# A change to a kernel

A Trainium2 kernel in raw Bass. Each change is traced through the code before it is run; then its result is given, and at the end why.

## The inputs

The reference program's inputs, by name, type and shape:

~~~text
L0_attn_x: float32 [4, 4096, 512]
L0_attn_w_in: float32 [1024, 512]
L0_attn_b_in: float32 [1024]
L0_attn_w_dt: float32 [512, 512]
L0_attn_b_dt: float32 [512]
L0_attn_A_log: float32 [512, 16]
L0_attn_w_B: float32 [16, 512]
L0_attn_b_B: float32 [16]
L0_attn_w_C: float32 [16, 512]
L0_attn_b_C: float32 [16]
L0_attn_D: float32 [512]
L0_attn_w_out: float32 [512, 512]
L0_attn_b_out: float32 [512]
L0_attn_gamma: float32 [512]
L0_attn_beta: float32 [512]
L0_ffn_Win: float32 [512, 64]
L0_ffn_bin_: float32 [64]
L0_ffn_W1: float32 [64, 16]
L0_ffn_b1: float32 [64, 16]
L0_ffn_W2: float32 [64, 16]
L0_ffn_b2: float32 [64]
L0_ffn_Wout: float32 [64, 512]
L0_ffn_bout: float32 [512]
L0_c: float32 [4, 512]
L0_wmod: float32 [512, 3072]
~~~

## The kernel

This version passes the check below. Parts that the changes do not touch are left out, as marked.

~~~python
def build_program(nc, ap, B, L, D, N, M, INNER):
    import concourse.bass as bass
# ... lines 3 to 9 stand in the diff
    T = 512
    TB = T // P
    KD = D // P
    NC = L // T
    NCH = B * NC
    U = N * KD
    J = INNER // 2
    EPS = 1e-5
    Q = 16
    FIRST = 4
    V_RING, DEC_RING, HS_RING, PR_RING, C_RING = 2, 6, 6, 5, 3
# ... lines 21 to 29 stand in the diff
    for name, count, size in PIECES:
        BEGIN[name] = TOTAL
        TOTAL += count * size
    def piece(name, n, done):
        return int((BEGIN[name] + n * LENGTH[name] + done) * U / TOTAL)
    def made(name, n):
        if name in ("dt", "z"):
            return made(name + "0", n) if n < 2 else made(name + "2", n - 2)
        return piece(name, n, LENGTH[name])
# ... lines 39 to 41 left out
    with ctx:
        def sb(name, shape, dt=f32):
            return ctx.enter_context(nc.sbuf_tensor(name, shape, dt))
# ... lines 45 to 62 stand in the diff
        neg_a = sb("neg_a", [P, KD, N])
        w1 = sb("w1", [P, J])
        b1 = sb("b1", [P, J])
        w2 = sb("w2", [P, J])
        b2 = sb("b2", [P, 1])
# ... lines 68 to 71 left out
        gs = sb("gain_shift", [P, 2, D])
        wout_g = sb("wout_g", [P, D])
        h_t = sb("h_t", [P, 2, KD, T])
        xn = sb("xn", [P, TB, D])
# ... lines 76 to 85 stand in the diff
        tmp = sb("tmp", [P, TB, D])
        gm = sb("gm", [P, T])
        state = sb("state", [P, U])
# ... lines 89 to 96 left out
        decay = work[:, at_dec:at_hs].rearrange("p (r t) -> p r t", r=DEC_RING)
        hs = work[:, at_hs:at_pr].rearrange("p (r t) -> p r t", r=HS_RING)
        pr = work[:, at_pr:].rearrange("p (r t) -> p r t", r=PR_RING)
# ... lines 100 to 131 stand in the diff
        x_loaded, xb_loaded, c_loaded, par_stored = (
            [ctx.enter_context(nc.semaphore(f"{n}_{m}")) for m in range(count)]
            for n, count in (("x_loaded", TB), ("xb_loaded", TB), ("c_loaded", C_RING), ("par_stored", 2)))
        def at(name, k, n):
            return (k + FIRST) * COUNT[name] + n if k < NCH else (NCH + FIRST) * COUNT[name]
# ... lines 137 to 151 left out
        def _(sp):
            count_up(sp, "SP")
            def load(dst, src):
                sp.dma_start(dst, src).then_inc(S["w_loaded"], Q)
# ... lines 156 to 159 left out
            sp.dma_start(c_t[:, :, :], ap["c_t"]).then_inc(S["c_exp"], Q)
            for n, part in enumerate((0, 1, 3, 4)):
                sp.dma_start(wm4[:, :, n * D:(n + 1) * D],
                             ap["wmod"][:, part * D:(part + 1) * D].rearrange("(k p) n -> p k n", p=P)
# ... lines 164 to 218 stand in the diff
                if n >= C_RING:
                    sp.wait_ge(S["prod_done"], at("prod_done", k, (n - C_RING) * KD + KD))
                else:
                    sp.wait_ge(S["prod_done"], at("prod_done", k - 1, (N + n - C_RING) * KD + KD))
                sp.dma_start(c_bc[:, (k * N + n) % C_RING, :], c_d[k % 2, n:n + 1, :].to_broadcast([P, T])
                             ).then_inc(c_loaded[(k * N + n) % C_RING], Q)
            def step(s, has_s, has_f, has_b, has_c):
                f, b, c = s + 1, s - 1, s - 2
                for i in range(U):
# ... lines 228 to 233 left out
                    if has_c and i in range(10, 10 + TB):
                        sp.wait_ge(S["out_done"], at("out_done", c, i - 9))
                        sp.dma_start(ap["out"][c * T + (i - 10) * P:c * T + (i - 9) * P, :], x1[:, i - 10, :]
                                     ).then_inc(S["stored"], Q)
# ... lines 238 to 244 stand in the diff
                        sp.wait_ge(S["cb_done"], at("cb_done", f, 1))
                        sp.wait_ge(S["prod_done"], at("prod_done", f - 2, U))
                        sp.dma_start(c_d[f % 2], cb_t[0:N, :]).then_inc(S["c_stored"], Q)
                    if has_s and s % NC == 0 and i == 40:
# ... lines 249 to 251 left out
                    if f + 1 < NCH and i == 60:
                        sp.wait_ge(S["ut_ps"], at("ut_ps", f, TB))
                        load_x(f + 1)
            steps(step)
            sp.wait_ge(S["stored"], at("stored", NCH - 1, TB * Q))
# ... lines 257 to 272 stand in the diff
                    gp.wait_ge(c_loaded[(s * N + n) % C_RING], ((s * N + n) // C_RING + 1) * Q)
                gp.wait_ge(S["scan_done"], at("scan_done", s, i + 1))
                gp.wait_ge(S["y_added"], at("y_added", s, r + 1 - PR_RING))
                gp.tensor_tensor(pr[:, (s * PRODS + r) % PR_RING, :], hs[:, (s * U + i) % HS_RING, :],
                                 c_bc[:, (s * N + n) % C_RING, :], ALU.mult).then_inc(S["prod_done"], 1)
            def dense(s, has_s, has_f, has_b, has_c):
# ... lines 279 to 293 left out
                for m in range(KD):
                    if has_f:
# ... lines 296 to 300 left out
                        if m == 0:
                            gp.wait_ge(S["x2_ps"], at("x2_ps", b, KD))
                            gp.wait_ge(S["xt_ps"], at("xt_ps", f, KD))
                            gp.wait_ge(S["xs_done"], at("xs_done", f, KD))
                        gp.wait_ge(S["dt_done"], at("dt_done", f, m + 1))
# ... lines 306 to 315 stand in the diff
                for i in range(U):
                    if has_s:
                        product(s, i)
                    beside.until(i)
            steps(step)
        @blk.tensor
        def _(pe):
            count_up(pe, "PE")
# ... lines 324 to 330 stand in the diff
                for k in range(KD):
                    last = mm(dn[0][:, m * B:(m + 1) * B], wm4[:, k, m * P:(m + 1) * P], c_t[:, k, :],
                              start=(k == 0), stop=(k == KD - 1))
            last.then_inc(S["mods_ps"], 1)
            pe.wait_ge(S["mods_done"], 1)
            pe.wait_ge(S["wmg_loaded"], 2 * Q)
            for g in range(B):
                pe.wait_ge(S["c_rep_done"], g + 1)
                pe.wait_ge(S["gate_done"], 2 * g)
                for n in range(2):
                    for k in range(KD):
                        last = mm(dn[n][:, :], c_rep[:, k, :], wmg[:, k, n * D:(n + 1) * D], start=(k == 0),
                                  stop=(k == KD - 1))
                last.then_inc(S["gates_ps"], 1)
# ... lines 345 to 352 stand in the diff
                    pe.wait_ge(S["v_done"], at("v_done", s, (n + 1) * TB))
                pe.wait_ge(S["scan_done"], at("scan_done", s, i - 1))
                for tb in range(TB):
                    last = turn(b_ps[:, i % 2, tb * P:(tb + 1) * P], v[:, n % V_RING, tb, j * P:(j + 1) * P])
# ... lines 357 to 363 stand in the diff
                last.then_inc(S["y_added"], 1)
            def add_unit(s, i):
# ... lines 366 to 371 left out
            def dense(s, has_s, has_f, has_b, has_c):
                f, b, c = s + 1, s - 1, s - 2
                if has_c:
# ... lines 375 to 381 stand in the diff
                if has_b:
                    for j in range(KD):
# ... lines 384 to 410 stand in the diff
                        yield piece("pre", tb, 0)
                        to = dn[1 - tb % 2]
                        if tb < 2:
                            pe.wait_ge(S["yzt_done"], at("yzt_done", b, tb + 3))
# ... lines 415 to 426 stand in the diff
                                      stop=(k == KD - 1))
                            if k == KD - 1:
                                last.then_inc(S["pre_ps"], 1)
                if has_f:
                    for j in range(KD):
# ... lines 432 to 438 left out
                        for tb in range(TB):
                            last = turn(dn[1 - j % 2][:, tb * P:(tb + 1) * P], xn[:, tb, j * P:(j + 1) * P])
                        last.then_inc(S["xt_ps"], 1)
                    for m in range(KD):
                        for k in range(KD):
# ... lines 444 to 448 left out
                            last = mm(dn[1 - m % 2][:, :], w_in[:, k, m * P:(m + 1) * P], h_t[:, f % 2, k, :],
# ... lines 450 to 452 left out
                if has_b:
                    for j in range(KD):
# ... lines 455 to 461 left out
                        for tb in range(TB):
                            last = turn(dn[1 - j % 2][:, tb * P:(tb + 1) * P], xn[:, tb, j * P:(j + 1) * P])
                        last.then_inc(S["x2_ps"], 1)
                if has_f:
                    for k in range(KD):
                        yield piece("cb", 0, k)
# ... lines 468 to 474 stand in the diff
                        to = dn[(0, 1, 1, 0)[m]]
                        for k in range(KD):
                            yield piece("dt0", m, k) if m < 2 else piece("dt2", m - 2, k)
# ... lines 478 to 485 left out
                            last = mm(to[:, :], w_dt[:, k, m * P:(m + 1) * P], xs_t[:, k, :], start=(k == 0),
# ... lines 487 to 489 left out
                        if m == 1:
                            yield piece("bt", 0, 0)
                            pe.wait_ge(S["vabs_done"], at("vabs_done", f, 1))
                            for tb in range(TB):
# ... lines 494 to 514 stand in the diff
                        pe.wait_ge(S["u_done"], at("u_done", f, KD))
                        if tb < 2:
                            pe.wait_ge(S["zmax_done"], at("zmax_done", s, tb + 1))
                        else:
                            pe.wait_ge(S["ut_done"], at("ut_done", f, tb - 1))
                        for j in range(KD):
# ... lines 521 to 536 stand in the diff
                            last.then_inc(S["s_ps"], 1)
            def step(s, has_s, has_f, has_b, has_c):
                f, b = s + 1, s - 1
                beside = Beside(dense(s, has_s, has_f, has_b, has_c))
# ... lines 541 to 556 left out
        def _(act):
            count_up(act, "ACT")
            A = nc.scalar.activation
            nc.scalar.preload_act_table_set("natural_log_exp_and_others")
            act.wait_ge(S["c_exp"], Q)
            A(c_tmp[:, :, :], c_t[:, :, :], ACT.Exp, scale=-1.0).then_inc(S["c_exp"], 1)
            act.wait_ge(S["w_loaded"], Q * N_WEIGHTS)
            A(neg_a[:, :, :], neg_a[:, :, :], ACT.Exp).then_inc(S["neg_done"], 1)
# ... lines 565 to 571 stand in the diff
                    act.wait_ge(S["dt_done"], at("dt_done", s, KD))
                act.wait_ge(S["scan_done"], at("scan_done", s, i + 1 - DEC_RING))
                A(decay[:, (s * U + i) % DEC_RING, :], dt_t[:, s % 2, j, :], ACT.Exp, scale=neg_a[:, j, n:n + 1]
                  ).then_inc(S["dec_done"], 1)
# ... lines 576 to 586 left out
            def dense(s, has_s, has_f, has_b, has_c):
# ... lines 588 to 611 left out
                if has_s:
                    for j in range(KD):
# ... lines 614 to 616 left out
                        A(pr[:, (s * PRODS + SKIP_AT + j) % PR_RING, :], xs_t[:, j, :], ACT.Copy,
                          scale=d_skip[:, j:j + 1]).then_inc(S["skip_done"], 1)
                if has_f:
                    for tb in range(TB):
                        yield 11 + tb // 2
                        if tb == 0:
                            act.wait_ge(S["nmrx_done"], at("nmrx_done", f, 1))
                        A(xn[:, tb, :], xn[:, tb, :], ACT.Identity, scale=norm[:, 0, tb, 9:10],
                          bias=norm[:, 0, tb, 8:9]).then_inc(S["xn_done"], 1)
                def deviation(tb):
                    yield made("pre", tb) + 2
                    act.wait_ge(S["mvp_done"], at("mvp_done", b, tb + 1))
                    A(norm[:, 1, tb, 8:9], norm[:, 1, tb, 7:8], ACT.Ln, bias=eps[:, :]).then_inc(S["lnp_done"], 1)
                    act.wait_ge(S["lnp_done"], at("lnp_done", b, tb + 1))
                    A(norm[:, 1, tb, 9:10], norm[:, 1, tb, 8:9], ACT.Exp, scale=-0.5
# ... lines 632 to 636 left out
                def second(part):
# ... lines 638 to 644 left out
                    for tb in range(2 * part, 2 * part + 2):
                        yield 30 + part
                        if tb == 0:
                            act.wait_ge(S["nmr2_done"], at("nmr2_done", b, 1))
                            act.wait_ge(S["xt_ps"], at("xt_ps", f, KD))
                        A(xn[:, tb, :], x1[:, tb, :], ACT.Identity, scale=norm[:, 2, tb, 9:10],
                          bias=norm[:, 2, tb, 8:9]).then_inc(S["xn2_done"], 1)
                if has_b:
                    for tb in range(TB - 1):
                        yield from deviation(tb)
                if has_f:
                    for j in range(KD):
                        yield made("xt", j)
                        act.wait_ge(S["xt_ps"], at("xt_ps", f, j + 1))
                        modulate(h_t[:, f % 2, j, :], dn[1 - j % 2][:, :], f // NC, KD + j, j, "h_done")
# ... lines 660 to 676 left out
                if has_f:
# ... lines 678 to 681 left out
                    for m in range(KD):
# ... lines 683 to 687 left out
                        A(tmp[:, m, :], tmp[:, m, :], ACT.Ln, bias=1.0).then_inc(S["ldt_done"], 1)
                        if m == 1:
                            yield made("bt", 0)
                            act.wait_ge(S["bt_ps"], at("bt_ps", f, 1))
# ... lines 692 to 710 stand in the diff
                f = s + 1
                beside = Beside(dense(s, has_s, has_f, has_b, has_c))
                for i in range(U):
                    if i + AHEAD < U:
# ... lines 715 to 722 left out
                    elif has_f:
                        input_of(f, (i + V_AHEAD) // TB - N, (i + V_AHEAD) % TB)
            steps(step)
        @blk.vector
        def _(dve):
# ... lines 728 to 735 stand in the diff
            V.reciprocal(c_tmp[:, :, :], c_tmp[:, :, :]).then_inc(S["c_rcp"], 1)
            dve.wait_ge(S["c_rcp"], 1)
            V.tensor_tensor(c_t[:, :, :], c_t[:, :, :], c_tmp[:, :, :], ALU.mult).then_inc(S["silu_c"], 1)
            dve.wait_ge(S["mods_ps"], 1)
            for n, plus in enumerate((0.0, 1.0, 0.0, 1.0)):
                last = V.tensor_scalar(mod[:, n * KD:(n + 1) * KD, :],
                                       dn[0][:, n * KD * B:(n + 1) * KD * B].rearrange("p (m b) -> p m b", b=B),
                                       plus, None, ALU.add)
            last.then_inc(S["mods_done"], 1)
            dve.wait_ge(S["w_loaded"], Q * N_WEIGHTS)
            dve.wait_ge(S["neg_done"], 1)
            V.tensor_scalar(neg_a[:, :, :], neg_a[:, :, :], -1.0, None, ALU.mult)
# ... lines 748 to 767 stand in the diff
                V.tensor_copy(c_rep[:, :, :], c_t[:, :, g:g + 1].to_broadcast([P, KD, P])
                              ).then_inc(S["c_rep_done"], 1)
                dve.wait_ge(S["gates_ps"], g + 1)
# ... lines 771 to 777 stand in the diff
                    dve.wait_ge(S["sign_done"], g * 6 + 3 * n + 2)
                    V.tensor_tensor(gate, sign, dn[n][:, :], ALU.mult).then_inc(S["sign_done"], 1)
                    dve.wait_ge(S["sign_done"], g * 6 + 3 * n + 3)
# ... lines 781 to 796 stand in the diff
                if before >= 0:
                    dve.wait_ge(S["prod_done"], at("prod_done", s, before + 1))
                else:
                    dve.wait_ge(S["prod_done"], at("prod_done", s - 1, U + before + 1))
# ... lines 801 to 814 left out
            def moments(n, tb, src, k, st, mv):
                V.bn_stats(norm[:, n, tb, 0:6], src).then_inc(S[st], 1)
                dve.wait_ge(S[st], at(st, k, tb + 1))
                V.bn_aggr(norm[:, n, tb, 6:8], norm[:, n, tb, 0:6]).then_inc(S[mv], 1)
            def dense(s, has_s, has_f, has_b, has_c):
                f, b, c = s + 1, s - 1, s - 2
# ... lines 821 to 835 stand in the diff
                        dve.wait_ge(x_loaded[tb], (f + 1) * Q)
                        moments(0, tb, xn[:, tb, :], f, "stx_done", "mvx_done")
# ... lines 838 to 869 left out
                if has_f:
                    for m in range(KD):
                        yield made("dt", m)
# ... lines 873 to 897 stand in the diff
                for i in range(U):
                    if has_s:
# ... lines 900 to 906 left out
def kernel(L0_attn_x, L0_attn_w_in, L0_attn_b_in, L0_attn_w_dt, L0_attn_b_dt, L0_attn_A_log, L0_attn_w_B,
# ... lines 908 to 914 left out
    B, L, D = L0_attn_x.shape
    N = L0_attn_A_log.shape[1]
    M, INNER = L0_ffn_W1.shape
    P = 128
    a = np.asarray
    columns = lambda v: a(v).reshape(-1, P).T
    arrays = {
        "x": a(L0_attn_x).reshape(B * L, D),
# ... lines 923 to 931 stand in the diff
    }
    arrays = {n: np.ascontiguousarray(v) for n, v in arrays.items()}
# ... lines 934 to 940 left out
~~~

## The check

Each version is built for the chip and then run in the instruction-level simulator with its race detector on. The run must end, and the outputs must be finite and agree with the reference within bounds. A version can fail by a data race, a semaphore race, a deadlock, NaN or inf, wrong values, a read of memory that it has not written, or a refusal by the build. The simulator fills memory that was never written with NaN and refuses most reads of bytes that still belong to an earlier tile. The race detector takes semaphore waits and drains, with what follows from them, as order. Queue order serves between TensorE's matmuls and transposes, except in the row-tile case below; on another engine it does not order a compute instruction's write after an earlier compute instruction's read, whatever the distance. It also counts as data races, when nothing orders them, two engines on one PSUM bank and 32-partition quadrant, reads included; two matmuls from different row tiles of one tiling mode into one bank and quadrant; and two Pool instructions in which different Q7 cores both read or both write the same 16 partitions, the cores being counted from each operand's start partition. A wait on an engine's compute instruction covers its earlier compute instructions. Most reads of SBUF or PSUM bytes last written under another tensor's name are refused, padding included.

## Change 1, to the kernel above

~~~diff
--- before.py
+++ after.py
@@ -3,7 +3,6 @@
     from concourse import mybir
     from contextlib import ExitStack
     f32 = mybir.dt.float32
-    f32r = mybir.dt.float32r
     ALU = mybir.AluOpType
     ACT = mybir.ActivationFunctionType
     P = 128
@@ -21,9 +20,9 @@
     LAG = 3
     SKIP_AT = 8
     PRODS = U + KD
-    PIECES = (("g", 1, 8), ("yz", KD, 0.5), ("out", TB, 1.25), ("pre", TB, 4.75), ("xt", KD, 0.5), ("xs", KD, 4),
-              ("x2", KD, 0.5), ("cb", 1, 4), ("dt0", 2, 4), ("bt", 1, 0.5), ("dt2", 2, 4), ("z0", 2, 4.25),
-              ("ut", TB, 0.5), ("z2", 2, 4.25), ("s", 1, 4))
+    PIECES = (("g", 1, 8), ("yz", KD, 0.5), ("out", TB, 1), ("pre", TB, 5), ("xt", KD, 0.5), ("xs", KD, 4),
+              ("x2", KD, 0.5), ("cb", 1, 4), ("dt0", 2, 4), ("bt", 1, 0.5), ("dt2", 2, 4), ("z0", 2, 4),
+              ("ut", TB, 0.5), ("z2", 2, 4), ("s", 1, 4))
     LENGTH = {name: size for name, _, size in PIECES}
     BEGIN = {}
     TOTAL = 0
@@ -45,18 +44,18 @@
         def pb(name, shape):
             return ctx.enter_context(nc.psum_tensor(name, shape, f32))
         par_d = nc.dram_tensor("par_d", (B, P, 3 * D), f32).ap()
-        bias_d = nc.dram_tensor("bias_d", (B, 2, D), f32).ap()
         c_d = nc.dram_tensor("c_d", (2, N, T), f32).ap()
         w_in = sb("w_in_t", [P, KD, 2 * D])
         w_dt = sb("w_dt_t", [P, KD, D])
         w_out = sb("w_out_t", [P, KD, D])
-        w_cb = sb("w_cb_t", [P, KD, 2 * N])
+        w_cb = sb("w_cb_t", [P, KD, P])
         win2 = sb("win2", [P, KD, 2 * M])
         w2_dg = sb("w2_dg", [P, J, P])
         ident = sb("ident", [P, P])
-        bias_rows = sb("bias_rows", [32, D], f32r)
-        sel = sb("sel", [32, 3, P], f32r)
+        b_out = sb("b_out_col", [P, KD])
+        b_out_t = sb("b_out_t", [P, KD, P])
         b_in = sb("b_in_col", [P, KD])
+        b_z = sb("b_z_col", [P, KD])
         b_dt = sb("b_dt_col", [P, KD])
         d_skip = sb("d_skip_col", [P, KD])
         b_cb = sb("b_cb_col", [2 * N, 1])
@@ -76,10 +75,11 @@
         u_t = xn[:, :, :].rearrange("p a b -> p (a b)").rearrange("p (k t) -> p k t", k=KD)
         xs_t = sb("xs_t", [P, KD, T])
         dt_t = sb("dt_t", [P, 2, KD, T])
+        y_sb = dt_t[:, :, :, :].rearrange("p c k t -> p c (k t)").rearrange("p c (b d) -> p c b d", b=TB)
         u_td = sb("u_td", [P, 2, TB, D])
         cb_t = sb("cb_t", [2 * N, T])
         b_td = sb("b_td", [P, 2, TB, N])
-        sz = sb("sz", [P, TB, D])
+        sz_t = sb("sz_t", [P, KD, T])
         proj = sb("proj", [P, KD, T])
         yz_t = h2_t = proj
         x1 = sb("x1", [P, TB, D])
@@ -100,32 +100,29 @@
         wm4 = work[:, 0:KD * 4 * D].rearrange("p (k n) -> p k n", k=KD)
         wmg = work[:, 0:KD * 2 * D].rearrange("p (k n) -> p k n", k=KD)
         row = lambda n: work[:, (2 * KD + n) * D:(2 * KD + n + 1) * D]
-        gamma_b, beta_b, wout_b, bout_b, sign, gate_a, gate_b = (row(n) for n in range(7))
+        gamma_b, beta_b, wout_b, sign, gate_a, gate_b = (row(n) for n in range(6))
         c_rep = row(7).rearrange("p (k n) -> p k n", k=KD)
         stage = [work[:, (4 * KD + 3 * n) * D:(4 * KD + 3 * n + 3) * D] for n in range(2)]
-        f_sel = x1[0:32, 0, 0:3 * P].rearrange("p (w c) -> p w c", w=3)
-        raw = [x1[0:1, 1, :], x1[0:1, 2, :], x1[0:1, 3, :]]
-        split = xs_t[0:1, :, :]
         y_ps = pb("y_ps", [P, TB, D])
         b_ps = pb("b_ps", [P, 2, T])
         dn = [pb("dense0", [P, T]), pb("dense1", [P, T])]
-        N_WEIGHTS = 4 + 5 * 2 + 7
-        once = """w_loaded b2_loaded wm_loaded wmg_loaded rows_loaded const_zeroed const_masks sel_copied
-        neg_done scal_done w2dg_done c_exp c_one c_rcp silu_c mods_ps mods_done c_rep_done gates_ps sign_done
-        gate_done par_made hi_done lo_done brows_loaded gs_loaded wg_loaded""".split()
+        N_WEIGHTS = 11 + 5 * 2
+        once = """w_loaded b2_loaded wm_loaded wmg_loaded rows_zeroed rows_loaded const_zeroed const_masks
+        neg_done scal_done w2top_done w2dg_done bout_done c_exp c_one c_rcp silu_c mods_ps mods_done c_rep_done gates_ps sign_done
+        gate_done par_made gs_loaded wg_loaded""".split()
         PER = {
             "SP": dict(stored=TB * Q, c_stored=Q),
-            "Pool": dict(prod_done=U, xsh_done=TB, x1_done=TB, dt_done=KD, u_done=KD, sz_done=TB),
+            "Pool": dict(prod_done=U, xsh_done=TB, x1_done=TB, dt_done=KD, u_done=KD, sz_done=KD),
             "PE": dict(b_made=U, y_added=PRODS, s_ps=1, g_used=J, yz_ps=KD, out_ps=TB, pre_ps=TB, xt_ps=KD, xs_ps=KD,
-                       cb_ps=1, bt_ps=1, x2_ps=KD, dt_ps=KD, z_ps=TB, ut_ps=TB),
+                       cb_ps=1, bt_ps=1, x2_ps=KD, dt_ps=KD, z_ps=KD, ut_ps=TB),
             "ACT": dict(dec_done=U, v_done=N * TB, rel_done=J, gm_done=1, lnp_done=TB, rstdp_done=TB,
                         lnx_done=1, rstdx_done=1, ln2_done=1, rstd2_done=1, t2_done=TB, xn_done=TB,
                         xn2_done=TB, skip_done=KD, h_done=KD, xs_done=KD, cb_done=1,
-                        bt_done=1, h2_done=KD, edt_done=KD, ldt_done=KD, ez_done=TB, lz_done=TB,
-                        sig_done=TB),
-            "DVE": dict(scan_done=U, state_done=U, nmrx_done=1, nmr2_done=1, yzt_done=KD, ut_done=TB, gated=TB, out_done=TB, stp_done=TB, mvp_done=TB, t1_done=TB, stx_done=TB,
+                        bt_done=1, h2_done=KD, edt_done=KD, ldt_done=KD, ez_done=KD, lz_done=KD,
+                        sig_done=KD),
+            "DVE": dict(scan_done=U, state_done=U, nmrx_done=1, nmr2_done=1, yzt_done=KD, ut_done=TB, y_copied=TB, out_done=TB, stp_done=TB, mvp_done=TB, t1_done=TB, stx_done=TB,
                         mvx_done=TB, st2_done=TB, mv2_done=TB,
-                        vpos_done=KD, vabs_done=KD, zc_done=TB, zmax_done=TB),
+                        vpos_done=KD, vabs_done=KD, zc_done=KD, zmax_done=KD),
         }
         COUNT = {n: c for names in PER.values() for n, c in names.items()}
         S = {n: ctx.enter_context(nc.semaphore(n)) for n in once + list(COUNT)}
@@ -164,55 +161,48 @@
                              ).then_inc(S["wm_loaded"], Q)
             load_x(0)
             load(w_in[:, :, :], ap["w_in_t"].rearrange("(k p) n -> p k n", p=P))
-            load(w_cb[:, :, :], ap["w_cb_t"].rearrange("(k p) n -> p k n", p=P))
+            sp.wait_ge(S["const_zeroed"], 2)
+            load(w_cb[:, :, 0:2 * N], ap["w_cb_t"].rearrange("(k p) n -> p k n", p=P))
             load(w_dt[:, :, :], ap["w_dt_t"].rearrange("(k p) n -> p k n", p=P))
             load(b_in[:, :], ap["b_in_c"])
+            load(b_z[:, :], ap["b_z_c"])
             load(b_dt[:, :], ap["b_dt_c"])
             load(d_skip[:, :], ap["D_c"])
             load(b_cb[:, :], ap["b_cb"].rearrange("(p a) -> p a", a=1))
             load(neg_a[:, :, :], ap["A_log_c"])
             load(w_out[:, :, :], ap["w_out_t"].rearrange("(k p) n -> p k n", p=P))
-            for n, src in enumerate(("b_out", "b_z")):
-                load(raw[n], ap[src].rearrange("(a n) -> a n", a=1))
+            load(b_out[:, :], ap["b_out_c"])
             for h in range(2):
                 load(win2[:, :, h * M:(h + 1) * M], ap["Win"].rearrange("(k p) n -> p k n", p=P))
                 load(bin2[h * M:(h + 1) * M, :], ap["bin"].rearrange("(p a) -> p a", a=1))
                 for dst, src in ((w1, "W1"), (b1, "b1"), (w2, "W2")):
                     load(dst[h * M:(h + 1) * M, :], ap[src][:, h * J:(h + 1) * J])
-            sp.wait_ge(S["const_zeroed"], 4)
+            sp.wait_ge(S["const_masks"], 2)
             sp.dma_start(b2[0:M, :], ap["b2"].rearrange("(p a) -> p a", a=1)).then_inc(S["b2_loaded"], Q)
             sp.wait_ge(S["mods_ps"], 1)
             for n, part in enumerate((2, 5)):
                 sp.dma_start(wmg[:, :, n * D:(n + 1) * D],
                              ap["wmod"][:, part * D:(part + 1) * D].rearrange("(k p) n -> p k n", p=P)
                              ).then_inc(S["wmg_loaded"], Q)
-            for dst, src in ((gamma_b, "gamma"), (beta_b, "beta"), (bout_b, "bout")):
+            for dst, src in ((gamma_b, "gamma"), (beta_b, "beta")):
                 sp.dma_start(dst, ap[src].rearrange("(a n) -> a n", a=1).to_broadcast([P, D])
                              ).then_inc(S["rows_loaded"], Q)
-            for h in range(2):
-                sp.dma_start(wout_b[h * M:(h + 1) * M, :], ap["Wout"]).then_inc(S["rows_loaded"], Q)
-            sp.wait_ge(S["lo_done"], 2)
-            for n in range(4):
-                sp.dma_start(bias_rows[n:n + 1, :].bitcast(f32), split[:, n, :]).then_inc(S["brows_loaded"], Q)
+            sp.wait_ge(S["rows_zeroed"], 1)
+            sp.dma_start(wout_b[0:M, :], ap["Wout"]).then_inc(S["rows_loaded"], Q)
+            sp.dma_start(wout_b[M:M + 1, :], ap["bout"].rearrange("(a n) -> a n", a=1)).then_inc(S["rows_loaded"], Q)
             for g in range(B):
                 sp.wait_ge(S["par_made"], 3 * (g + 1))
                 sp.dma_start(par_d[g], stage[g % 2]).then_inc(par_stored[g % 2], Q)
-                if g == 0:
-                    sp.wait_ge(S["brows_loaded"], 4 * Q)
-                sp.wait_ge(S["lo_done"], 3 + g)
-                sp.dma_start(bias_d[g:g + 1], split[:, 2 * (g % 2):2 * (g % 2) + 2, :]
-                             ).then_inc(par_stored[g % 2], Q)
             def load_gain(k):
                 if k == 0:
                     for p in range(min(B, 2)):
-                        sp.wait_ge(par_stored[p], (B + 1 - p) // 2 * 2 * Q)
+                        sp.wait_ge(par_stored[p], (B + 1 - p) // 2 * Q)
                 sp.wait_ge(S["x1_done"], at("x1_done", k, 0))
                 sp.dma_start(gs[:, :, :], par_d[k // NC, :, 0:2 * D].rearrange("p (a n) -> p a n", a=2)
                              ).then_inc(S["gs_loaded"], Q)
             def load_wout(k):
                 sp.wait_ge(S["out_ps"], at("out_ps", k, 0))
                 sp.dma_start(wout_g[:, :], par_d[k // NC, :, 2 * D:3 * D]).then_inc(S["wg_loaded"], Q)
-                sp.dma_start(bias_rows[4:6, :].bitcast(f32), bias_d[k // NC]).then_inc(S["wg_loaded"], Q)
             def spread_c(k, n):
                 if n == 0:
                     sp.wait_ge(S["c_stored"], at("c_stored", k, Q))
@@ -238,7 +228,6 @@
                     if has_b and i in range(13, 13 + TB):
                         if i == 13:
                             sp.wait_ge(S["stored"], at("stored", c, TB * Q))
-                            sp.wait_ge(S["lo_done"], 2 + B)
                         sp.dma_start(x1[:, i - 13, :], ap["x"][b * T + (i - 13) * P:b * T + (i - 12) * P, :]
                                      ).then_inc(xb_loaded[i - 13], Q)
                     if has_f and i == made("cb", 0) + 2:
@@ -257,16 +246,16 @@
         @blk.gpsimd
         def _(gp):
             count_up(gp, "Pool")
-            for t, val in ((ident[:, :], 0.0), (f_sel, 0.0), (bias_rows[:, :].bitcast(f32), 0.0), (b2[:, :], 0.0)):
+            for t, val in ((ident[:, :], 0.0), (w_cb[:, :, :], 0.0), (w2_dg[:, :, :], 0.0), (b2[:, :], 0.0)):
                 gp.memset(t, val).then_inc(S["const_zeroed"], 1)
             gp.wait_ge(S["const_zeroed"], 4)
             def select(view, base, pattern):
                 gp.affine_select(out=view, in_=view, compare_op=ALU.not_equal, fill=1.0, base=base, pattern=pattern,
                                  channel_multiplier=1).then_inc(S["const_masks"], 1)
             select(ident[:, :], 0, [[-1, P]])
-            select(f_sel, 0, [[-2, 3], [0, P]])
-            gp.wait_ge(S["const_masks"], 2)
-            select(f_sel, -1, [[-2, 3], [0, P]])
+            select(b2[:, :], -M, [[0, 1]])
+            gp.wait_ge(S["mods_done"], 1)
+            gp.memset(wout_b, 0.0).then_inc(S["rows_zeroed"], 1)
             def product(s, i):
                 n, j, r = i // KD, i % KD, prod_of(i)
                 if j == 0:
@@ -306,10 +295,10 @@
                         gp.tensor_tensor(u_t[:, m, :], dt_t[:, f % 2, m, :], xs_t[:, m, :], ALU.mult
                                          ).then_inc(S["u_done"], 1)
                 if has_s:
-                    for tb in range(TB):
-                        yield min(made("z", tb) + 3, U - 1)
-                        gp.wait_ge(S["sig_done"], at("sig_done", s, tb + 1))
-                        gp.tensor_tensor(sz[:, tb, :], sz[:, tb, :], tmp[:, tb, :], ALU.mult
+                    for m in range(KD):
+                        yield min(made("z", m) + 3, U - 1)
+                        gp.wait_ge(S["sig_done"], at("sig_done", s, m + 1))
+                        gp.tensor_tensor(sz_t[:, m, :], sz_t[:, m, :], tmp[:, m, :], ALU.mult
                                          ).then_inc(S["sz_done"], 1)
             def step(s, has_s, has_f, has_b, has_c):
                 beside = Beside(dense(s, has_s, has_f, has_b, has_c))
@@ -324,7 +313,7 @@
             mm = nc.tensor.matmul
             def turn(dst, src):
                 return nc.tensor.transpose(dst, src, ident[:, :])
-            pe.wait_ge(S["const_masks"], 3)
+            pe.wait_ge(S["const_masks"], 1)
             pe.wait_ge(S["silu_c"], 1)
             pe.wait_ge(S["wm_loaded"], Q * 4)
             for m in range(4 * KD):
@@ -345,8 +334,7 @@
             pe.wait_ge(S["gate_done"], 2 * B)
             pe.wait_ge(S["w_loaded"], Q * N_WEIGHTS)
             pe.wait_ge(S["w2dg_done"], 1)
-            pe.wait_ge(S["sel_copied"], 1)
-            pe.wait_ge(S["brows_loaded"], 4 * Q)
+            pe.wait_ge(S["bout_done"], 1)
             def turn_v(s, i):
                 n, j = i // KD, i % KD
                 if j == 0:
@@ -357,7 +345,7 @@
                 last.then_inc(S["b_made"], 1)
             def add_y(s, r, j):
                 if r == 0:
-                    pe.wait_ge(S["gated"], at("gated", s - 1, TB))
+                    pe.wait_ge(S["y_copied"], at("y_copied", s - 1, TB))
                 for tb in range(TB):
                     last = mm(y_ps[:, tb, j * P:(j + 1) * P], pr[:, (s * PRODS + r) % PR_RING, tb * P:(tb + 1) * P],
                               ident[:, :], is_transpose=True, start=(r == 0), stop=(r == PRODS - 1))
@@ -375,7 +363,7 @@
                     for j in range(J):
                         yield piece("g", 0, j)
                         if j == 0:
-                            pe.wait_ge(S["zmax_done"], at("zmax_done", b, TB))
+                            pe.wait_ge(S["zmax_done"], at("zmax_done", b, KD))
                         pe.wait_ge(S["rel_done"], at("rel_done", c, j + 1))
                         mm(dn[0][:, :], w2_dg[:, j, :], tmp[:, j % TB, :], start=(j == 0), stop=(j == J - 1)
                            ).then_inc(S["g_used"], 1)
@@ -384,27 +372,26 @@
                         yield piece("yz", j, 0)
                         if j == 0:
                             pe.wait_ge(S["rel_done"], at("rel_done", c, J))
-                            pe.wait_ge(S["zmax_done"], at("zmax_done", b, TB))
-                            pe.wait_ge(S["gated"], at("gated", b, TB))
+                            pe.wait_ge(S["zmax_done"], at("zmax_done", b, KD))
+                            pe.wait_ge(S["y_copied"], at("y_copied", b, TB))
                         if j == 1:
                             pe.wait_ge(S["gm_done"], at("gm_done", c, 1))
                         if j >= 2:
                             pe.wait_ge(S["yzt_done"], at("yzt_done", b, j - 1))
                         for tb in range(TB):
-                            last = turn(dn[1 - j % 2][:, tb * P:(tb + 1) * P], sz[:, tb, j * P:(j + 1) * P])
+                            last = turn(dn[1 - j % 2][:, tb * P:(tb + 1) * P], y_sb[:, b % 2, tb, j * P:(j + 1) * P])
                         last.then_inc(S["yz_ps"], 1)
                 if has_c:
                     for tb in range(TB):
                         yield piece("out", tb, 0)
                         if tb == 0:
                             pe.wait_ge(S["gm_done"], at("gm_done", c, 1))
-                            pe.wait_ge(S["wg_loaded"], (c // NC + 1) * 2 * Q)
+                            pe.wait_ge(S["wg_loaded"], (c // NC + 1) * Q)
                         if tb < 2:
                             pe.wait_ge(S["yzt_done"], at("yzt_done", b, tb + 3))
                         else:
                             pe.wait_ge(S["out_done"], at("out_done", c, tb - 1))
-                        mm(dn[1 - tb % 2][:, :], sel[:, 2, :], bias_rows[:, :], start=True, stop=False)
-                        mm(dn[1 - tb % 2][:, :], gm[:, tb * P:(tb + 1) * P], wout_g[:, :], start=False, stop=True
+                        mm(dn[1 - tb % 2][:, :], gm[:, tb * P:(tb + 1) * P], wout_g[:, :], start=True, stop=True
                            ).then_inc(S["out_ps"], 1)
                 if has_b:
                     for tb in range(TB):
@@ -415,12 +402,14 @@
                             pe.wait_ge(S["out_done"], at("out_done", c, tb + 3))
                         else:
                             pe.wait_ge(S["t1_done"], at("t1_done", b, tb - 1))
-                        mm(to[:, :], sel[:, 0, :], bias_rows[:, :], start=True, stop=False)
+                        for j in range(KD):
+                            mm(to[:, j * P:(j + 1) * P], b_out_t[:, j, :], ident[:, :], is_transpose=True,
+                               start=(j == 0), stop=False)
                         for j in range(KD):
                             mm(to[:, j * P:(j + 1) * P], h_t[:, b % 2, j, tb * P:(tb + 1) * P], ident[:, :],
                                is_transpose=True, start=False, stop=False)
                         for k in range(KD):
-                            yield piece("pre", tb, 0.75 + k)
+                            yield piece("pre", tb, 1 + k)
                             if tb == 0 and k == 0:
                                 pe.wait_ge(S["yzt_done"], at("yzt_done", b, KD))
                             last = mm(to[:, :], yz_t[:, k, tb * P:(tb + 1) * P], w_out[:, k, :], start=False,
@@ -468,7 +457,7 @@
                         if k == 0:
                             pe.wait_ge(S["xs_done"], at("xs_done", f, KD))
                             pe.wait_ge(S["h2_done"], at("h2_done", b, 3))
-                        last = mm(dn[1][0:2 * N, :], w_cb[:, k, :], xs_t[:, k, :], start=(k == 0), stop=(k == KD - 1))
+                        last = mm(dn[1][:, :], w_cb[:, k, :], xs_t[:, k, :], start=(k == 0), stop=(k == KD - 1))
                         if k == KD - 1:
                             last.then_inc(S["cb_ps"], 1)
                     for m in range(KD):
@@ -494,21 +483,22 @@
                                 last = nc.tensor.transpose(dn[0][:, tb * 2 * N:(tb + 1) * 2 * N],
                                                            cb_t[:, tb * P:(tb + 1) * P], ident[0:2 * N, 0:2 * N])
                             last.then_inc(S["bt_ps"], 1)
-                def gate_input(tb):
-                    to = dn[1 - tb % 2]
-                    mm(to[:, :], sel[:, 1, :], bias_rows[:, :], start=True, stop=False)
+                def gate_input(m):
                     for k in range(KD):
-                        yield piece("z0", tb, k) if tb < 2 else piece("z2", tb - 2, k)
-                        last = mm(to[:, :], h_t[:, s % 2, k, tb * P:(tb + 1) * P], w_in[:, k, D:2 * D], start=False,
-                                  stop=(k == KD - 1))
+                        yield piece("z0", m, k) if m < 2 else piece("z2", m - 2, k)
+                        if m < 2 and k == 0:
+                            pe.wait_ge(S["vabs_done"], at("vabs_done", f, m + 3))
+                            pe.wait_ge(S["h2_done"], at("h2_done", b, m + 3))
+                        if m >= 2 and k == 0:
+                            pe.wait_ge(S["ut_done"], at("ut_done", f, m + 1))
+                            pe.wait_ge(S["zmax_done"], at("zmax_done", s, m - 1))
+                        last = mm(dn[1 - m % 2][:, :], w_in[:, k, D + m * P:D + (m + 1) * P], h_t[:, s % 2, k, :],
+                                  start=(k == 0), stop=(k == KD - 1))
                         if k == KD - 1:
                             last.then_inc(S["z_ps"], 1)
                 if has_s:
-                    for tb in range(2):
-                        yield piece("z0", tb, 0)
-                        pe.wait_ge(S["vabs_done"], at("vabs_done", f, tb + 3))
-                        pe.wait_ge(S["h2_done"], at("h2_done", b, tb + 3))
-                        yield from gate_input(tb)
+                    for m in range(2):
+                        yield from gate_input(m)
                 if has_f:
                     for tb in range(TB):
                         yield piece("ut", tb, 0)
@@ -521,16 +511,13 @@
                             last = turn(dn[1 - tb % 2][:, j * P:(j + 1) * P], u_t[:, j, tb * P:(tb + 1) * P])
                         last.then_inc(S["ut_ps"], 1)
                 if has_s:
-                    for tb in range(2, TB):
-                        yield piece("z2", tb - 2, 0)
-                        pe.wait_ge(S["ut_done"], at("ut_done", f, tb + 1))
-                        pe.wait_ge(S["zmax_done"], at("zmax_done", s, tb - 1))
-                        yield from gate_input(tb)
+                    for m in range(2, KD):
+                        yield from gate_input(m)
                 if has_b:
                     for k in range(KD):
                         yield piece("s", 0, k)
                         if k == 0:
-                            pe.wait_ge(S["zmax_done"], at("zmax_done", s, TB - 1))
+                            pe.wait_ge(S["zmax_done"], at("zmax_done", s, KD - 1))
                             pe.wait_ge(S["h2_done"], at("h2_done", b, KD))
                         last = mm(dn[1][:, :], win2[:, k, :], h2_t[:, k, :], start=(k == 0), stop=(k == KD - 1))
                         if k == KD - 1:
@@ -565,7 +552,7 @@
             act.wait_ge(S["scal_done"], 1)
             act.wait_ge(S["mods_done"], 1)
             for p in range(min(B, 2)):
-                act.wait_ge(par_stored[p], (B + 1 - p) // 2 * 2 * Q)
+                act.wait_ge(par_stored[p], (B + 1 - p) // 2 * Q)
             def decays(s, i):
                 n, j = i // KD, i % KD
                 if i == 0:
@@ -692,19 +679,19 @@
                             A(b_td[:, f % 2, :, :],
                               dn[0][:, 0:TB * 2 * N].rearrange("p (b n) -> p b n", b=TB)[:, :, N:2 * N], ACT.Copy
                               ).then_inc(S["bt_done"], 1)
-                def sigmoid(tb):
-                    yield made("z", tb) + 1
-                    act.wait_ge(S["zmax_done"], at("zmax_done", s, tb + 1))
-                    A(tmp[:, tb, :], tmp[:, tb, :], ACT.Exp, scale=-1.0).then_inc(S["ez_done"], 1)
-                    yield min(made("z", tb) + 2, U - 1)
-                    act.wait_ge(S["ez_done"], at("ez_done", s, tb + 1))
-                    A(tmp[:, tb, :], tmp[:, tb, :], ACT.Ln, bias=1.0).then_inc(S["lz_done"], 1)
-                    yield min(made("z", tb) + 3, U - 1)
-                    act.wait_ge(S["lz_done"], at("lz_done", s, tb + 1))
-                    A(tmp[:, tb, :], tmp[:, tb, :], ACT.Exp, scale=-1.0).then_inc(S["sig_done"], 1)
+                def sigmoid(m):
+                    yield made("z", m) + 1
+                    act.wait_ge(S["zmax_done"], at("zmax_done", s, m + 1))
+                    A(tmp[:, m, :], tmp[:, m, :], ACT.Exp, scale=-1.0).then_inc(S["ez_done"], 1)
+                    yield min(made("z", m) + 2, U - 1)
+                    act.wait_ge(S["ez_done"], at("ez_done", s, m + 1))
+                    A(tmp[:, m, :], tmp[:, m, :], ACT.Ln, bias=1.0).then_inc(S["lz_done"], 1)
+                    yield min(made("z", m) + 3, U - 1)
+                    act.wait_ge(S["lz_done"], at("lz_done", s, m + 1))
+                    A(tmp[:, m, :], tmp[:, m, :], ACT.Exp, scale=-1.0).then_inc(S["sig_done"], 1)
                 if has_s:
-                    for tb in range(TB):
-                        yield from sigmoid(tb)
+                    for m in range(KD):
+                        yield from sigmoid(m)
             AHEAD = DEC_RING - 2
             V_AHEAD = TB + 2
             def step(s, has_s, has_f, has_b, has_c):
@@ -728,8 +715,6 @@
             count_up(dve, "DVE")
             V = nc.vector
             V.memset(eps[:, :], EPS)
-            dve.wait_ge(S["const_masks"], 3)
-            V.tensor_copy(sel[:, :, :], f_sel).then_inc(S["sel_copied"], 1)
             dve.wait_ge(S["c_exp"], Q + 1)
             V.tensor_scalar(c_tmp[:, :, :], c_tmp[:, :, :], 1.0, None, ALU.add).then_inc(S["c_one"], 1)
             dve.wait_ge(S["c_one"], 1)
@@ -748,20 +733,20 @@
             dve.wait_ge(S["b2_loaded"], Q)
             V.scalar_tensor_tensor(b1[:, :], w1[:, :], bin2[:, :], b1[:, :], ALU.mult, ALU.add
                                    ).then_inc(S["scal_done"], 1)
+            dve.wait_ge(S["const_zeroed"], 3)
+            dve.wait_ge(S["const_masks"], 1)
             for j in range(J):
-                last = V.tensor_scalar(w2_dg[:, j, :], ident[:, :], w2[:, j:j + 1], None, ALU.mult)
+                last = V.tensor_scalar(w2_dg[:, j, 0:M], ident[:, 0:M], w2[:, j:j + 1], None, ALU.mult)
+            last.then_inc(S["w2top_done"], 1)
+            dve.wait_ge(S["w2top_done"], 1)
+            for j in range(J):
+                last = V.scalar_tensor_tensor(w2_dg[:, j, 0:M], ident[:, M:P], w2[:, j:j + 1], w2_dg[:, j, 0:M],
+                                              ALU.mult, ALU.add)
             last.then_inc(S["w2dg_done"], 1)
-            def halves(src, n):
-                V.tensor_copy(split[:, n, :].bitcast(f32r), src).then_inc(S["hi_done"], 1)
-            def rest(src, n, count):
-                dve.wait_ge(S["hi_done"], count)
-                V.tensor_tensor(split[:, n + 1, :].bitcast(f32r), src, split[:, n, :], ALU.subtract
-                                ).then_inc(S["lo_done"], 1)
-            for n in range(2):
-                halves(raw[n], 2 * n)
-                rest(raw[n], 2 * n, n + 1)
+            V.tensor_copy(b_out_t[:, :, :], b_out[:, :].rearrange("p (k a) -> p k a", a=1).to_broadcast([P, KD, P])
+                          ).then_inc(S["bout_done"], 1)
             dve.wait_ge(S["silu_c"], 1)
-            dve.wait_ge(S["rows_loaded"], 5 * Q)
+            dve.wait_ge(S["rows_loaded"], 4 * Q)
             for g in range(B):
                 if g:
                     dve.wait_ge(S["gates_ps"], g)
@@ -771,7 +756,6 @@
                 for n, gate in enumerate((gate_a, gate_b)):
                     if g:
                         dve.wait_ge(S["par_made"], 3 * g)
-                        dve.wait_ge(S["lo_done"], 2 + g)
                     V.tensor_scalar(sign, dn[n][:, :], 0.0, 2.0, ALU.is_ge, ALU.mult).then_inc(S["sign_done"], 1)
                     dve.wait_ge(S["sign_done"], g * 6 + 3 * n + 1)
                     V.tensor_scalar(sign, sign, -1.0, None, ALU.add).then_inc(S["sign_done"], 1)
@@ -781,16 +765,10 @@
                     V.scalar_tensor_tensor(gate, gate, 0.25, sign, ALU.max, ALU.mult).then_inc(S["gate_done"], 1)
                     dve.wait_ge(S["gate_done"], g * 2 + n + 1)
                 if g >= 2:
-                    dve.wait_ge(par_stored[g % 2], g // 2 * 2 * Q)
+                    dve.wait_ge(par_stored[g % 2], g // 2 * Q)
                 to = stage[g % 2]
                 for n, (gate, by) in enumerate(((gate_a, gamma_b), (gate_a, beta_b), (gate_b, wout_b))):
                     V.tensor_tensor(to[:, n * D:(n + 1) * D], gate, by, ALU.mult).then_inc(S["par_made"], 1)
-                V.tensor_tensor(raw[2], gate_b[0:1, :], bout_b[0:1, :], ALU.mult).then_inc(S["hi_done"], 1)
-                dve.wait_ge(S["hi_done"], 3 + 2 * g)
-                if g < 2:
-                    dve.wait_ge(S["brows_loaded"], 4 * Q)
-                halves(raw[2], 2 * (g % 2))
-                rest(raw[2], 2 * (g % 2), 4 + 2 * g)
             def scan(s, i):
                 n, j = i // KD, i % KD
                 before = i - HS_RING
@@ -821,15 +799,17 @@
                 if has_b:
                     for tb in range(TB):
                         yield 3 + tb // 2
-                        dve.wait_ge(S["sz_done"], at("sz_done", b, tb + 1))
+                        dve.wait_ge(S["dec_done"], at("dec_done", b, U))
+                        dve.wait_ge(S["u_done"], at("u_done", b, KD))
                         dve.wait_ge(S["y_added"], at("y_added", b, PRODS))
-                        V.tensor_tensor(sz[:, tb, :], sz[:, tb, :], y_ps[:, tb, :], ALU.mult
-                                        ).then_inc(S["gated"], 1)
+                        V.tensor_copy(y_sb[:, b % 2, tb, :], y_ps[:, tb, :]).then_inc(S["y_copied"], 1)
                     for j in range(KD):
                         yield made("yz", j)
                         dve.wait_ge(S["yz_ps"], at("yz_ps", b, j + 1))
                         dve.wait_ge(S["s_ps"], at("s_ps", c, 1))
-                        V.tensor_copy(yz_t[:, j, :], dn[1 - j % 2][:, :]).then_inc(S["yzt_done"], 1)
+                        dve.wait_ge(S["sz_done"], at("sz_done", b, j + 1))
+                        V.tensor_tensor(yz_t[:, j, :], sz_t[:, j, :], dn[1 - j % 2][:, :], ALU.mult
+                                        ).then_inc(S["yzt_done"], 1)
                 if has_f:
                     for tb in range(TB):
                         yield 6 + tb // 2
@@ -873,25 +853,27 @@
                         to = dn[(0, 1, 1, 0)[m]]
                         dve.wait_ge(S["dt_ps"], at("dt_ps", f, m + 1))
                         dve.wait_ge(S["dec_done"], at("dec_done", b, U))
+                        dve.wait_ge(S["yz_ps"], at("yz_ps", b, KD))
                         V.tensor_scalar(dt_t[:, f % 2, m, :], to[:, :], b_dt[:, m:m + 1], 0.0, ALU.add, ALU.max
                                         ).then_inc(S["vpos_done"], 1)
                         dve.wait_ge(S["x1_done"], at("x1_done", b, m + 1))
                         dve.wait_ge(S["vpos_done"], at("vpos_done", f, m + 1))
                         V.scalar_tensor_tensor(tmp[:, m, :], dt_t[:, f % 2, m, :], -2.0, to[:, :], ALU.mult, ALU.add
                                                ).then_inc(S["vabs_done"], 1)
-                for tb in range(TB):
-                    if has_f and tb == 2:
+                for m in range(KD):
+                    if has_f and m == 2:
                         for ub in range(TB):
                             yield made("ut", ub)
                             dve.wait_ge(S["ut_ps"], at("ut_ps", f, ub + 1))
                             V.tensor_copy(u_td[:, f % 2, ub, :], dn[1 - ub % 2][:, :]).then_inc(S["ut_done"], 1)
                     if has_s:
-                        yield made("z", tb)
-                        dve.wait_ge(S["z_ps"], at("z_ps", s, tb + 1))
-                        dve.wait_ge(S["yz_ps"], at("yz_ps", b, KD))
-                        V.tensor_copy(sz[:, tb, :], dn[1 - tb % 2][:, :]).then_inc(S["zc_done"], 1)
-                        dve.wait_ge(S["dt_done"], at("dt_done", f, tb + 1))
-                        V.tensor_scalar(tmp[:, tb, :], dn[1 - tb % 2][:, :], -87.0, None, ALU.max
+                        yield made("z", m)
+                        dve.wait_ge(S["z_ps"], at("z_ps", s, m + 1))
+                        dve.wait_ge(S["yzt_done"], at("yzt_done", b, m + 1))
+                        V.tensor_scalar(sz_t[:, m, :], dn[1 - m % 2][:, :], b_z[:, m:m + 1], None, ALU.add
+                                        ).then_inc(S["zc_done"], 1)
+                        dve.wait_ge(S["dt_done"], at("dt_done", f, m + 1))
+                        V.tensor_scalar(tmp[:, m, :], dn[1 - m % 2][:, :], b_z[:, m:m + 1], -87.0, ALU.add, ALU.max
                                         ).then_inc(S["zmax_done"], 1)
             def step(s, has_s, has_f, has_b, has_c):
                 beside = Beside(dense(s, has_s, has_f, has_b, has_c))
@@ -923,9 +905,9 @@
         "w_in_t": a(L0_attn_w_in).T, "w_dt_t": a(L0_attn_w_dt).T, "w_out_t": a(L0_attn_w_out).T,
         "w_cb_t": np.concatenate([a(L0_attn_w_C), a(L0_attn_w_B)]).T,
         "b_cb": np.concatenate([a(L0_attn_b_C), a(L0_attn_b_B)]),
-        "b_in_c": columns(a(L0_attn_b_in)[:L0_attn_x.shape[2]]), "b_z": a(L0_attn_b_in)[L0_attn_x.shape[2]:], "b_dt_c": columns(L0_attn_b_dt), "D_c": columns(L0_attn_D),
+        "b_in_c": columns(a(L0_attn_b_in)[:D]), "b_z_c": columns(a(L0_attn_b_in)[D:]), "b_dt_c": columns(L0_attn_b_dt), "D_c": columns(L0_attn_D),
         "A_log_c": a(L0_attn_A_log).reshape(-1, P, N).transpose(1, 0, 2),
-        "b_out": L0_attn_b_out, "gamma": L0_attn_gamma, "beta": L0_attn_beta,
+        "b_out_c": columns(L0_attn_b_out), "gamma": L0_attn_gamma, "beta": L0_attn_beta,
         "Win": L0_ffn_Win, "bin": L0_ffn_bin_, "W1": L0_ffn_W1, "b1": L0_ffn_b1, "W2": L0_ffn_W2,
         "b2": L0_ffn_b2, "Wout": L0_ffn_Wout, "bout": L0_ffn_bout,
         "c_t": a(L0_c).T.reshape(-1, P, B).transpose(1, 0, 2), "wmod": L0_wmod,
~~~

### Trace

1. The hunks, in order.
 - `f32r` goes. PIECES: out 1, pre 5, z0/z2 4.
 - Buffers: `bias_d`, `bias_rows`, `sel`, `sz`, `f_sel`, `raw`, `split`, `bout_b` go. `w_cb` widens to [P,KD,P]; `b_out`, `b_out_t`, `b_z`, `sz_t` come; `y_sb` is a view of `dt_t`.
 - Rows of `work` renumbered: gamma 0, beta 1, wout 2, sign 3, gates 4 and 5; `c_rep` stays at 7.
 - Semaphores: `rows_zeroed`, `w2top_done`, `bout_done`, `y_copied` come; `sz_done`, `z_ps`, `ez/lz/sig`, `zc/zmax` count KD.
 - SP: loads, Wout with bout as row M, `par_stored` one Q per g, `wg_loaded` one Q.
 - Pool: zeroes `w_cb`, `w2_dg`, `b2`, `wout_b`; b2[M]=1 by select; gate product on `sz_t`.
 - PE: yz turns `y_sb`; out is one matmul; pre starts with transposes of `b_out_t`; cb has 128 columns; z is transposed.
 - ACT: sigmoid by m. DVE: `w2_dg` in two halves, `b_out_t`, `y_copied`, `yz_t` product, z.

2. Sizes. TB = 4, and KD·P = D, with D ≤ 512 because `dn` [P,T] takes D columns in `pre`; views such as `u_t` of `xn` need D = T = 512, so KD = 4. Per partition `w_cb` grows by 4(128−2N)·4 ≤ 2 KiB, `b_out_t` adds 2 KiB, `b_out`/`b_z` 32 bytes; `bias_rows` (2 KiB) and `sel` (1.5 KiB) leave; `sz_t` equals `sz`. Net growth is under 1 KiB. Total left out.

3. w_loaded count. Loads by `load`: w_in, w_cb, w_dt, b_in, b_z, b_dt, d_skip, b_cb, neg_a, w_out, b_out = 11, then 5·2. `N_WEIGHTS = 11 + 5 * 2`. Old: w_in, w_cb, w_dt, b_in, b_dt, d_skip, b_cb, neg_a, w_out = 9, plus 2 raws = 11 = 4+7. Agrees.

4. Constants. Pool memsets: ident, w_cb, w2_dg, b2, each +1 on `const_zeroed`, in Pool order. SP waits `const_zeroed` ≥ 2 before loading w_cb[:, :, 0:2N]: a wait on the second covers the first, so w_cb is zeroed. `select(b2, -M, [[0,1]])`: value = −M + p, not_equal keeps, fill 1.0 at p = M. SP then waits `const_masks` ≥ 2 and writes b2[0:M]. b2 is [P,1], in place; ordered. DVE waits b2_loaded and is therefore after both masks. The semaphore wait by partial count on one engine is in order.

5. Does every consumer of ident wait? PE waits `const_masks` ≥ 1, the first select. DVE `const_masks` ≥ 1 before `ident[:, 0:M]`. Good. `w2_dg` zeroed: `const_zeroed` ≥ 3. Both halves: ident[:,0:M] times w2 gives diagonal for p<M; then ident[:, M:P] with column c hits p = M+c, so row M+c sums into output column c. Width M must equal P−M, so M = 64; INNER halves already load h·M:(h+1)·M into P-row tiles, thus 2M = P. DVE in-place pass 2 waits `w2top_done`. The two SBUF inputs all start at partition 0.

6. Row M of gm. g output: dn[0] row M is 0 since w2_dg columns M: stay zero; then gm = dn[0] + b2 (left-out line, presumably bias b2) gives 1.0 at row M, 0 beyond. Previously w2_dg = ident·w2 gave both halves, with wout_b repeated and b2 zero in the upper half, consistent with gm = Identity plus bias. `wout_g` row M = gate_b·bout: gate_b is over all 128 partitions. Rows above M+1 are zero from the memset. Right.

7. `wout_b` memset in `work`, which holds wm4 first. Pool waits `mods_done` ≥ 1, after `mods_ps`, so matmuls reading wm4 are finished and wm4's DMA landed. wout_b is row 2KD+2 = 10, past wmg (8 rows of 512). SP's DMAs wait `rows_zeroed` ≥ 1. rows_loaded: gamma, beta, two Wout pieces = 4Q, matching `4 * Q`. Does Pool's wait cycle? mods_done needs PE, DVE, ACT c_exp and `wm_loaded`; PE needs const_masks 1, issued before. The DVE mods path waits `mods_ps` before w_loaded; SP waits const_zeroed, const_masks, before mods_ps: all issued by Pool before. No cycle.

8. Overlaps of rows. gamma row 8, beta 9, wout 10, sign 11, gates 12, 13; c_rep row 15, stage from row 16. No overlap. Removed `bout_b` shifts only.

9. par_stored: one DMA per g, on g%2. For g≥2 the wait `g // 2 * Q`: g=2 → Q. load_gain (B+1−p)//2·Q: B=2 gives Q each; ACT equal. wg_loaded: (c//NC+1)·Q with one DMA per load_wout. Its old accompaniment, the wait on `out_ps` of k, guards the prior readers of wout_g. Good.
 The removed `lo_done` ≥ 2+B before x1's load at i == 13 guarded x1 rows as scratch; x1 no longer is scratch.

10. `split` lived in xs_t and `raw` in x1; both gone. In setup, DVE's removed wait `const_masks` 3 preceded `eps` only. `b_out_t`: reads b_out after w_loaded full (DVE waited earlier). PE waits bout_done. Copy from a broadcast is legal in form.

11. pre: transposes of b_out_t: in [P, P] with b_out[p,j] in every column; transposed gives out[t, p] = b_out[j·P+p]. Right. `start=(j == 0)`: the first clears the whole bank's bits and writes 128 columns; the j = 1..3 columns have clear bits and overwrite, then h_t accumulates. fp32 transposes set bits, by the Trainium skill's PSUM page; the existing h_t transposes accumulate likewise, `y_ps` too. Yields: 1 + k up to 4, total 5. Good: bias 512 + h 512 columns.

12. y_sb is in dt_t's slot b%2. Who else uses slot b%2? During step s, b = s−1, f = s+1, so f%2 = b%2: the dt of f overwrites it later. y copy writes at step s slot b%2 at i=3; earlier readers of dt_t[b%2]: ACT decays of b (`dec_done(b,U)`), Pool u_t product of b (`u_done(b,KD)`), DVE's vabs read, Pool's dt_done (precedes u_done). All covered: vabs is DVE's own earlier read, at f=b; Pool's u product waits dt_done, which needs ldt, which needs vabs. Readers: PE waits `y_copied(b,TB)`. Next writer: vpos of f waits `yz_ps(b,KD)`. Then Pool writes dt_t of f after that. Closed.
 Layout: dt_t[P,2,KD,T] flattened to (k t) then (b d): 2048 = 4·512. Written and read under one view; same tensor name. Good.

13. y_ps free: add_y r==0 waits `y_copied(s-1,TB)`. During step s the copy is of b at i=3, and y_added(s, 0) follows; LAG = 3. Is the DVE able to reach it? DVE does scans 0–3 of s, and then at dense `until(3)` copies. The old `gated` had the same place, with `sz_done` an extra wait; now dec_done(b) and u_done(b) are earlier. prod ring 5 and HS ring 6 permit these scans. No cycle.

14. sz_done dependency: Pool multiplies at `min(made("z", m)+3, U-1)` of step s; DVE's yzt waits `sz_done(b,j+1)` in the next step. sz_t reuse: z copy of s waits `yzt_done(b, m+1)`, which is the DVE's own earlier instruction; yzt read sz_t[:, m]. Pool's read-write of b is covered by sz_done. Good. tmp: Pool reads tmp[m] as sigmoid; next writer of tmp in the following step is rel (ACT, for c)? Formerly `gated` carried sz_done to writers such as t1. Question: who now orders the next tmp writer after Pool's read? Old chain: sz_done(b,TB) → gated → yz etc.; the first tmp write of the step is either modulated `rel` or V `t1`. PE g reads tmp after rel. rel's code lies in lines 588 to 611, unprinted; it may wait sz_done directly, since the old PE g step waited only zmax. The visible vabs write waits `x1_done(b,m+1)`, which follows pre, yzt, hence sz_done(b).

15. PE dn banks. g takes dn[0] after zmax(b,KD): last z m=3 uses dn[0]. yz j=0 uses dn[1], waiting rel_done and zmax. z m<2: vabs m+3, h2 m+3; m=0→dn[1]: vabs 3 (dn[1], m=2), good; m=1→dn[0]: vabs 4. z m≥2: m=2 waits ut_done 3 (tb=2 on dn[1]). Good. z semantics: out[d, t] with w_in column block D+m·P and h_t moving. Right. zc is +b_z per partition on DVE, then zmax adds b_z, max −87: z ≥ −87 so exp(87) is finite. The two [P,1] scalar/immediate mix is allowed.
 zmax waits `dt_done(f,m+1)`, guarding tmp; its step-0 form unchanged.

16. yz_ps for vpos: when has_b is false, at(b<0) counts are primed through FIRST; `count_up` handles it. yzt product: `sz_t` in0 in SBUF, other in PSUM: one PSUM input. s_ps(c) guards proj. Pool's product has both SBUF operands.
 cb now writes all 128 rows of dn[1]; ACT reads 0:2N. Zero columns make the rest zero. In step dn[1] release: h2_done(b,3) unchanged.

17. Deadlock by order: yzt on DVE waits sz_done(b) at made("yz") ≥ the g section; Pool's sz at U−1 of step b precedes its step s. For c-rounds without has_b no waits. PE yz waits y_copied at piece yz, after DVE's i=4 copies. At the edge step s=NCH, has_s false: still dec_done(b,U) counts. ACT sigmoid of s at U−1 precedes. No cycle found.

18. Weighing. The riskiest new access is `y_sb` over `dt_t`; it closes by `dec_done`/`u_done` before the write and `yz_ps` before the overwrite. What stays open is the unprinted `rel` wait on tmp and the gm line. The forecast is a pass.

Verdict before the run: it passes the check (chance of passing: 73 in 100).

### Result

The version passed the check. It also gave the right result on a Trainium2 chip.

## Why change 1 passed

A near version deadlocked:

~~~text
DeadlockException: Deadlock detected!
simulate(): machine quiescent with 7 timeline(s) still parked — deadlock:
  Core 0: ACT is stuck at I-39626 (Activation, kernel.py:542): w_loaded (Sem100) is 336 and must be >= 352. Everything found on this core that adds to it has run; SP I-84 (DMACopy, kernel.py:151) is the last in program order.
  Core 0: DVE is stuck at I-51857 (EventSemaphore, just before kernel.py:736): w_loaded (Sem100) is 336 and must be >= 352. Everything found on this core that adds to it has run; SP I-84 (DMACopy, kernel.py:151) is the last in program order.
[cut]
~~~

From that version to this one (the hunks that bear on the fault; 9 others are left out):

~~~diff
--- before.py
+++ after.py
@@ -106,7 +107,7 @@
         b_ps = pb("b_ps", [P, 2, T])
         dn = [pb("dense0", [P, T]), pb("dense1", [P, T])]
-        N_WEIGHTS = 3 + 5 * 2 + 9
+        N_WEIGHTS = 11 + 5 * 2
         once = """w_loaded b2_loaded wm_loaded wmg_loaded rows_zeroed rows_loaded const_zeroed const_masks
-        neg_done scal_done w2top_done w2dg_done c_exp c_one c_rcp silu_c mods_ps mods_done c_rep_done gates_ps sign_done
+        neg_done scal_done w2top_done w2dg_done bout_done c_exp c_one c_rcp silu_c mods_ps mods_done c_rep_done gates_ps sign_done
         gate_done par_made gs_loaded wg_loaded""".split()
         PER = {
@@ -171,5 +172,5 @@
             load(neg_a[:, :, :], ap["A_log_c"])
             load(w_out[:, :, :], ap["w_out_t"].rearrange("(k p) n -> p k n", p=P))
-            load(b_out[:, :], ap["b_out"].rearrange("(a n) -> a n", a=1).to_broadcast([P, D]))
+            load(b_out[:, :], ap["b_out_c"])
             for h in range(2):
                 load(win2[:, :, h * M:(h + 1) * M], ap["Win"].rearrange("(k p) n -> p k n", p=P))
~~~

The place that could most easily have broken is the weight-load count, because this change rewrites both the `load(...)` list and `N_WEIGHTS`. SP issues eleven single loads (`w_in`, `w_cb`, `w_dt`, `b_in`, `b_z`, `b_dt`, `d_skip`, `b_cb`, `neg_a`, `w_out`, `b_out`) and 2·5 in the `for h in range(2)` loop. Each adds `Q` = 16, so `w_loaded` ends at 21·16 = 336. `N_WEIGHTS = 11 + 5 * 2` asks for exactly 336.

The near version has `N_WEIGHTS = 3 + 5 * 2 + 9` = 22, so its waits ask for 352. Its diff swaps one `b_out` load for another and adds or removes none, so it also reached 336. That is the message: "w_loaded (Sem100) is 336 and must be >= 352", with everything that adds to it already run. ACT and DVE park there for ever; the instruction ACT holds is likely the `neg_a` Exp behind `act.wait_ge(S["w_loaded"], Q * N_WEIGHTS)`.

The deciding rule, from the code and the message, is that a wait above the sum of all increments never passes. The near version stopped in its setup, so the run does not show whether the rest of it was right.

The trace in hindsight. The forecast was right. Step 3 decided it: 11 + 10 loads against `N_WEIGHTS`.

Step 10 is false: "DVE's removed wait `const_masks` 3 preceded `eps` only". It followed the `eps` memset and preceded the `sel` copy and everything later on DVE; `dve.wait_ge(S["const_masks"], 1)` now guards the `ident` reads.

Step 17 is false: "For c-rounds without has_b no waits". Under `has_c` alone PE still waits on `zmax_done` and `yzt_done` at `b`, which `at` caps at the final totals.

Step 2 is false in "views such as `u_t` of `xn` need D = T = 512": TB·D equals KD·T for every D that P divides, so that view fits any such D. It is `tmp[:, m, :]`, with D columns and written from `dn` with T columns, that needs D = T.

Step 14 is false in "the old PE g step waited only zmax": that step also waits on `rel_done` for each `j`, in a line that the change leaves as it was.

Steps 6, 12, 14 and 16 rest partly on left-out lines (`gm`, the `dt_done` chain, `rel`, `count_up`). The pass settles in the simulator step 14's open doubt about the next `tmp` writer.

To carry over. When a change swaps loads that share one counted semaphore, recount every increment, loops included, against the constant the waits use; one load too many in the constant parks every waiter.
